# A change to a kernel

A Trainium2 kernel in raw Bass. Each change is traced through the code before it is run; then its result is given, and at the end why.

## The inputs

From the reference program:

~~~python
kernel_name = 'mk_cond_seq_d2_seqx_r4_d7c5d6'
~~~

The reference program's inputs, by name, type and shape:

~~~text
x: float32 [64, 64, 512]
itok_B_17_1546: int32 [64]
itok_B_1_2: int32 [64]
_lenS: int32 [64]
L0_cond_Wq: float32 [512, 512]
L0_cond_Wk: float32 [512, 512]
L0_cond_Wv: float32 [512, 512]
L0_cond_Wp: float32 [512, 512]
L0_cond_bp: float32 [512]
L0_cond_cW1: float32 [512, 2048]
L0_cond_cb1: float32 [2048]
L0_cond_cW2: float32 [2048, 512]
L0_cond_cb2: float32 [512]
L0_cond_mW1: float32 [1024, 2048]
L0_cond_mb1: float32 [2048]
L0_cond_mW2: float32 [2048, 512]
L0_cond_mb2: float32 [512]
L1_cond_W_down: float32 [3, 512, 256]
L1_cond_b_down: float32 [3, 256]
L1_cond_W_up: float32 [3, 256, 512]
L1_cond_b_up: float32 [3, 512]
L1_cond_gamma: float32 [3, 512]
L1_cond_beta: float32 [3, 512]
~~~

## The kernel

This version passes the check below. Parts that the changes do not touch are left out, as marked.

~~~python
from contextlib import ExitStack
import concourse.bass as bass
from concourse import mybir
P = 128
F32 = mybir.dt.float32
F32R = mybir.dt.float32r
I32 = mybir.dt.int32
ALU = mybir.AluOpType
ACT = mybir.ActivationFunctionType
AX_X = mybir.AxisListType.X
B, S, D = 64, 64, 512
H = 4 * D
R, KD = 3, 256
TOK = 512
NT = B * S // TOK
BT = TOK // S
DC = D // P
JH = H // P
NP = TOK // P
SCALE = float(D) ** -0.5
LN_EPS = 1e-5
W1_STAGE, W1_RING, W2_RING = 4, 8, 2
W1_AHEAD = 4
QT, QA, QC, QM = DC, DC, JH, 2 * JH
Q_PRE = QT + QA + QC
Q_ITER = QT + QM + QA + QC
G_PRE = DC + DC + JH
G_ITER = DC + JH + DC + JH
LATE = B - BT
NG = 2 * R
NPAIR = B // 2 + 2 * ((R - 1) // 2)
NSLOT = 2 * NPAIR
UNROLL = 4
LOOPS = (NPAIR - 3) // UNROLL
CB1, MB1, BP, CB2, MB2 = 0, JH, 2 * JH, 2 * JH + DC, 2 * JH + 2 * DC
NBIAS = 2 * JH + 3 * DC
def program(nc, xT, xk, w1c, w1m, w2c, w2m, wqT, wkT, wvT, wp, bias, target, role,
            wd, wu, bd, bu, gamma, beta, out):
    wa_dram = nc.dram_tensor("wa_blocks", (2 * DC, P, D), F32).ap()
    z_dram = nc.dram_tensor("z_by_batch", (B, P, DC * S), F32).ap()
    ctx = ExitStack()
    with ctx:
        def sb(name, shape, dt=F32, on=ctx):
            return on.enter_context(nc.sbuf_tensor(name, shape, dt))
        def sem(name):
            return ctx.enter_context(nc.semaphore(name))
        def f32(ap):
            return ap.bitcast(F32)
        def hl(name, shape, on=ctx):
            return sb(name + "_hi", shape, F32R, on), sb(name + "_lo", shape, F32R, on)
# ... lines 51 to 69 left out
        t_hi, t_lo = hl("t", [P, DC, TOK], early)
        y_hi, y_lo = hl("y", [P, DC, TOK], early)
# ... lines 72 to 77 left out
            before = sb("before", [B, B], on=tile0)
# ... lines 79 to 90 left out
            rows_f = sb("rows_f", [R, KD + D], on=tile0)
            rows_hi, rows_lo = hl("rows", [R, KD + D], tile0)
# ... lines 93 to 99 left out
        w1_st = sb("w1_st", [P, W1_STAGE, D], on=main)
        w1_hi, w1_lo = hl("w1", [P, W1_RING, D], main)
        a_hi, a_lo = hl("a", [P, DC, TOK], main)
        c_hi, c_lo = hl("c", [P, DC, TOK], main)
# ... lines 104 to 140 left out
        def bank(name):
            return ctx.enter_context(nc.psum_tensor(name, [P, 512], F32))
        hb = [bank("hb0"), bank("hb1")]
        acc = [bank(f"acc{c}") for c in range(DC)]
        sp_bank = bank("scores")
        y_bank = bank("yb")
        def s_parts(bank):
            return bank[:, 0:2 * P].rearrange("p (h n) -> p h n", h=2)
        def pt_part(bank):
            return bank[:, 2 * P:3 * P]
        def y_parts(bank):
            return bank[:].rearrange("p (c h n) -> p c h n", c=2, h=2)
# ... lines 153 to 159 left out
        w1_hi_s, w1_lo_s = sem("w1_hi_split"), sem("w1_lo_split")
# ... lines 161 to 176 left out
        ohb_s, zero_p = sem("onehot_bias"), sem("p_exp_zeroed")
        qk_loaded = [sem(f"wq_wk_loaded{k}") for k in range(DC)]
        wv_loaded, wp_loaded = sem("wv_loaded"), sem("wp_loaded")
        qw_hi, qw_lo = sem("projection_hi"), sem("projection_lo")
        wa_mm, wa_out, wa_stored = sem("product_mm"), sem("product_out"), sem("product_stored")
        sort_in, sort_v, sort_mm, sorted_s = sem("roles_loaded"), sem("sort_vector"), sem("sort_mm"), sem("order_ready")
        l1_loaded, l1_hi, l1_lo = [sem("down_loaded"), sem("up_loaded")], sem("adapter_hi"), sem("adapter_lo")
        rows_loaded = sem("bias_rows_loaded")
        row_hi, row_lo, row_in = sem("bias_row_hi"), sem("bias_row_lo"), sem("bias_row_moved")
        gb_loaded, ones_s, mhalf_s = sem("gamma_beta_loaded"), sem("ones_ready"), sem("minus_half")
        zl = [sem(f"z_loaded{k}") for k in range(4)]
# ... lines 188 to 191 left out
        a_stored = [sem("first_stored0"), sem("first_stored1")]
        b_stored = [sem("second_stored0"), sem("second_stored1")]
        zb_rows = zb[:].rearrange("p b c s -> p (b c s)").rearrange("p (k n) -> p k n", k=DC)
        def bcol(col):
            return bias_sb[:, col:col + 1]
        block = ctx.enter_context(nc.Block())
        @block.sync
        def _(sp):
            for k in range(DC):
                sp.dma_start(xr[:, k, :], wqT[:, k, :]).then_inc(qk_loaded[k], 16)
                sp.dma_start(zb_rows[:, k, :], wkT[:, k, :]).then_inc(qk_loaded[k], 16)
            sp.dma_start(x_st[:], xT[0]).then_inc(x0_loaded, 16)
            sp.dma_start(wv_st[:], wvT).then_inc(wv_loaded, 16)
            sp.dma_start(role_i[:], role).then_inc(sort_in, 16)
            sp.dma_start(bias_sb[:], bias).then_inc(const_in, 16)
            sp.dma_start(tgt_i[:], target.to_broadcast([P, B])).then_inc(const_in, 16)
            sp.wait_ge(qw_lo, 2 * DC)
            sp.dma_start(zb_rows, wp).then_inc(wp_loaded, 16)
            for r in range(R):
                sp.dma_start(f32(brow[0:1, r, :]), f32(rows_hi[r:r + 1, :])).then_inc(row_in, 16)
                sp.dma_start(f32(brow[1:2, r, :]), f32(rows_lo[r:r + 1, :])).then_inc(row_in, 16)
            for k in range(2):
                sp.wait_ge(wa_out, DC * (k + 1))
                sp.dma_start(wa_dram[k * DC:(k + 1) * DC].rearrange("j p n -> p j n"), w1_st[:]).then_inc(wa_stored, 16)
            sp.wait_ge(wa_stored, 32)
            def load_w1(q, k, src, reuse=True):
                if reuse:
                    sp.wait_ge(w1_lo_s, q - (W1_STAGE - 1))
                sp.dma_start(w1_st[:, k % W1_STAGE, :], src).then_inc(w1_loaded[k % W1_STAGE], 16)
            def load_w2(n, k, src, reuse=True):
                if reuse:
                    sp.wait_ge(w2_lo_s, n - (W2_RING - 1))
                sp.dma_start(w2_st[:, k % W2_RING, :], src).then_inc(w2_loaded[k % W2_RING], 16)
            def head(q, n_end, src, w2_last, w2_next):
                for c in range(W1_AHEAD):
                    load_w1(q + c, c, src[c])
                    if w2_last is w2c:
                        load_w2(n_end - 3 + c, JH - 3 + c, w2_last[JH - 3 + c] if c < 3 else w2_next[0])
                    elif c % 2:
                        load_w2(n_end - 1 + c // 2, JH - 1 + c // 2, w2_last[JH - 1] if c == 1 else w2_next[0])
            def body_m(q, n):
                for k in range(W1_AHEAD, QM):
                    load_w1(q + k, k, w1m[k])
                    if k % 2:
                        j = (k - W1_AHEAD) // 2 + 1
                        load_w2(n + j, j, w2m[j])
            def body_c(q, n):
                for k in range(W1_AHEAD, QC):
                    load_w1(q + k, k, w1c[k])
                    load_w2(n + k - 3, k - 3, w2c[k - 3], reuse=not (isinstance(n, int) and k - 3 < W2_RING))
# ... lines 242 to 261 left out
            def load_z(n, slot):
                for k, table in enumerate((first_t, second_t)):
                    b = sp.value_load(table[0:1, bass.ds(n, 1)], min_val=0, max_val=B - 1)
                    sp.dma_start(zs[:, slot, k, :, :].rearrange("p c s -> p (c s)"),
                                 z_dram[bass.ds(b, 1)].rearrange("o p f -> (o p) f")).then_inc(zl[slot], 16)
            def store_second(n, slot):
                b = sp.value_load(second_t[0:1, bass.ds(n, 1)], min_val=0, max_val=B - 1)
                dst = out[bass.ds(b, 1)].rearrange("o s d -> (o s) d")
                sp.wait_ge(yo_s, n + 1)
                sp.wait_ge(a_stored[slot], (n - slot) * 8 + 16)
                sp.dma_start(dst, yo[S:2 * S, slot, :]).then_inc(b_stored[slot], 16)
# ... lines 273 to 276 left out
            for n in range(4):
                load_z(n, n)
            sp.wait_ge(w1_lo_s, q + QM)
            sp.wait_ge(w2_lo_s, n_end)
            sp.dma_start(gam[:], gamma.to_broadcast([P, R, D])).then_inc(gb_loaded, 16)
# ... lines 282 to 285 left out
            def unit(m, u, load):
                if load:
                    sp.wait_ge(zl_s, m + 3)
                    load_z(m + 6, (u + 2) % 4)
                store_second(m, u % 2)
# ... lines 291 to 302 left out
        def _(pool):
            pool.dma_start(rows_f[:, 0:KD], bd).then_inc(rows_loaded, 16)
            pool.dma_start(rows_f[:, KD:KD + D], bu).then_inc(rows_loaded, 16)
            nc.gpsimd.memset(ident[:], 0.0).then_inc(pool_c, 1)
            nc.gpsimd.memset(before[:], 1.0).then_inc(pool_c, 1)
# ... lines 308 to 320 left out
            def load_xk(t, p):
                pool.dma_start(xk_st[:, p % 2, :], xk[bass.ds(t * NP + p, 1)].rearrange("o p d -> (o p) d")
                               ).then_inc(xk_loaded[p % 2], 16)
# ... lines 324 to 330 left out
            with pool.Fori(0, NT - 1) as i:
                for p in range(NP):
                    pool.wait_ge(xk_lo_s, i * NP + (NP + p - 1))
                    load_xk(i + 1, p)
                pool.wait_ge(x_lo_s, i * DC + 2 * DC)
# ... lines 336 to 349 left out
            def inverse_std(n, slot, reuse):
                pool.wait_ge(ve_s, n + 1)
                if reuse:
                    pool.wait_ge(yn_s, n - 1)
                nc.gpsimd.tensor_tensor(rstd[:, slot:slot + 1], veps[:, slot:slot + 1], mhalf[:],
                                        ALU.pow).then_inc(rstd_s, 1)
                pool.wait_ge(rstd_s, n + 1)
                nc.gpsimd.tensor_tensor(nbias[:, slot:slot + 1], negm[:, slot:slot + 1], rstd[:, slot:slot + 1],
                                        ALU.mult).then_inc(nb_s, 1)
            def store_first(n, slot):
                b = pool.value_load(first_t[0:1, bass.ds(n, 1)], min_val=0, max_val=B - 1)
                dst = out[bass.ds(b, 1)].rearrange("o s d -> (o s) d")
                pool.wait_ge(yo_s, n + 1)
                pool.dma_start(dst, yo[0:S, slot, :]).then_inc(a_stored[slot], 16)
            inverse_std(0, 0, False)
            inverse_std(1, 1, False)
            store_first(0, 0)
            with pool.Fori(0, LOOPS) as k:
                for u in range(UNROLL):
                    inverse_std(k * UNROLL + (2 + u), u % 2, True)
                    store_first(k * UNROLL + (1 + u), (1 + u) % 2)
            for n in range(LOOPS * UNROLL + 2, NPAIR):
                inverse_std(n, n % 2, True)
                store_first(n - 1, (n - 1) % 2)
            store_first(NPAIR - 1, (NPAIR - 1) % 2)
            for s in range(2):
                pool.wait_ge(a_stored[s], 16 * ((NPAIR + 1 - s) // 2))
        @block.scalar
        def _(act):
            for k in range(DC):
                act.wait_ge(qk_loaded[k], 32)
                nc.scalar.copy(t_hi[:, k, :], xr[:, k, :]).then_inc(qw_hi, 1)
                nc.scalar.copy(y_hi[:, k, :], zb_rows[:, k, :]).then_inc(qw_hi, 1)
            def split_w1(q, k):
                if isinstance(q, int) and q < 2 * DC:
                    act.wait_ge(wa_out, DC if q < DC else 2 * DC)
                else:
                    act.wait_ge(w1_loaded[k % W1_STAGE], (q - 2 * DC - k % W1_STAGE) * (16 // W1_STAGE) + 16)
                nc.scalar.copy(w1_hi[:, k % W1_RING, :], w1_st[:, k % W1_STAGE, :]).then_inc(w1_hi_s, 1)
            def split_w2(n, k):
                act.wait_ge(w2_loaded[k % W2_RING], (n - k % W2_RING) * (16 // W2_RING) + 16)
                act.wait_ge(acc_mm, n - 1)
                nc.scalar.copy(w2_hi[:, k % W2_RING, :], w2_st[:, k % W2_RING, :]).then_inc(w2_hi_s, 1)
            def split_x(t, c):
                if isinstance(t, int) and t == 0:
                    act.wait_ge(x0_loaded, 16)
                else:
                    act.wait_ge(x_loaded, t * 16)
                nc.scalar.copy(x_hi[:, c, :], x_st[:, c, :]).then_inc(x_hi_s, 1)
            def softmax(m):
                act.wait_ge(nmx_s, m + 1)
                for k in range(2):
                    r = slice(k * S, (k + 1) * S)
                    ins = nc.scalar.activation(pe_[r, r], s_sb[r, :], ACT.Exp, bias=nmx[r, :], scale=SCALE,
                                               accum_out=rs[r, :])
                ins.then_inc(exp_s, 1)
            def split_xk(m, p):
                act.wait_ge(xk_loaded[p % 2], (m - p % 2) * 8 + 16)
                nc.scalar.copy(xk_hi[:], xk_st[:, p % 2, :]).then_inc(xk_hi_s, 1)
            def split_pt(m, bank):
                act.wait_ge(pt_mm, m + 1)
                nc.scalar.copy(pt_hl[:, 0], pt_part(bank)).then_inc(pt_hi_s, 1)
            def split_y(m, p, h):
                act.wait_ge(y_sum, m * 2 + h + 1)
                nc.scalar.copy(y_hi[:, 2 * h:2 * h + 2, p * P:(p + 1) * P], y_sb[:, 2 * h:2 * h + 2]).then_inc(y_hi_s, 1)
            def attention(m, s):
                p = s // 4
                if s % 4 == 0:
                    softmax(m + p)
                if s % 4 == 1:
                    split_pt(m + p, sp_bank)
                    split_xk(m + p, p)
                if s % 4 == 2:
                    split_y(m + p, p, 0)
                    split_y(m + p, p, 1)
            def stage_a(g, q, pos):
                for c in range(DC):
                    act.wait_ge(h_mm, g + c + 1)
                    nc.scalar.activation(a_hi[:, c, :], hb[c % 2][:], ACT.Identity,
                                         bias=bcol(BP + c)).then_inc(h_hi_s, 1)
                    split_w1(q + c + W1_AHEAD, pos + c + W1_AHEAD)
            def gelu(g, j, col):
                act.wait_ge(h_mm, g + j + 1)
                act.wait_ge(h_lo_s, g + j - 1)
                nc.scalar.activation(h_hi[:, j % 2, :], hb[j % 2][:], ACT.Gelu, bias=bcol(col + j))
                nc.scalar.activation(hf[:, j % 2, :], hb[j % 2][:], ACT.Gelu,
                                     bias=bcol(col + j)).then_inc(h_hi_s, 1)
            def stage_c(g, q, pos, n, x_next):
                for j in range(JH):
                    split_w1(q + j + W1_AHEAD, pos + j + W1_AHEAD)
                    gelu(g, j, CB1)
                    split_w2(n + j + 1, j + 1)
                    if 4 <= j < 4 + DC:
                        split_x(x_next, j - 4)
# ... lines 444 to 456 left out
                            split_z(j - (JH - 2), j - (JH - 2))
            def split_l1(j):
                for load, w, j0 in ((0, wd_hi, 4), (1, wu_hi, 10)):
                    if j0 <= j < j0 + R:
                        act.wait_ge(l1_loaded[load], 16)
                        nc.scalar.copy(w[:, j - j0].rearrange("p k n -> p (k n)"), l1_st[:, j - j0, :]).then_inc(l1_hi, 1)
            def split_z(n, slot):
                if isinstance(n, int) and n < 2:
                    act.wait_ge(l1_lo, 2 * R)
                act.wait_ge(zl[slot], (n - slot) * 8 + 32)
                nc.scalar.copy(z_hi[:, slot].rearrange("p c (k s) -> p c k s", k=2),
                               zs[:, slot].rearrange("p k c s -> p c k s")).then_inc(zh_s, 1)
            def cms_hi(t):
                for c in range(DC):
                    act.wait_ge(cf_s, t * DC + c + 1)
                    nc.scalar.copy(c_hi[:, c, :], cf[:, c, :]).then_inc(c_hi_s, 1)
            for c in range(DC):
                split_x(0, c)
            for k in range(DC):
                split_w1(k, k)
            act.wait_ge(wv_loaded, 16)
            for c in range(DC):
                act.wait_ge(h_mm, c + 1)
                nc.scalar.copy(t_hi[:, c, :], hb[c % 2][:]).then_inc(h_hi_s, 1)
                if c == 0:
                    act.wait_ge(wp_loaded, 16)
                nc.scalar.copy(a_hi[:, c, :], wv_st[:, c, :]).then_inc(qw_hi, 1)
                nc.scalar.copy(c_hi[:, c, :], zb_rows[:, c, :]).then_inc(qw_hi, 1)
            act.wait_ge(zero_p, 1)
            softmax(0)
            for p in range(NP):
                split_pt(p, s_banks0[p % 2])
                split_xk(p, p)
                if p + 1 < NP:
                    softmax(p + 1)
                else:
                    for k in range(2):
                        split_w1(DC + k, DC + k)
                split_y(p, p, 0)
                split_y(p, p, 1)
            for k in range(2, DC):
                split_w1(DC + k, DC + k)
            stage_a(DC, QT, QT)
            act.wait_ge(row_in, 2 * R * 16)
            act.wait_ge(w2_loaded[0], 16)
            nc.scalar.copy(w2_hi[:, 0, :], w2_st[:, 0, :]).then_inc(w2_hi_s, 1)
            for j in range(JH):
                split_w1(QT + QA + j + W1_AHEAD, j + W1_AHEAD)
                gelu(2 * DC, j, CB1)
                if j == 0:
                    act.wait_ge(w2_loaded[1], 16)
                    nc.scalar.copy(w2_hi[:, 1, :], w2_st[:, 1, :]).then_inc(w2_hi_s, 1)
                else:
                    split_w2(j + 1, j + 1)
                if 4 <= j < 4 + DC:
                    split_x(1, j - 4)
            with act.Fori(0, NT - 1) as i:
                g = i * G_ITER + G_PRE
                q = i * Q_ITER + Q_PRE
                n = i * (2 * JH) + JH
                for c in range(DC):
                    for e in ((), (0, 1), (2,), (3,))[c]:
                        act.wait_ge(cf_s, i * DC + e + 1)
                        nc.scalar.copy(c_hi[:, e, :], cf[:, e, :]).then_inc(c_hi_s, 1)
                    act.wait_ge(h_mm, g + c + 1)
                    nc.scalar.copy(t_hi[:, c, :], hb[c % 2][:]).then_inc(h_hi_s, 1)
                    split_w1(q + c + W1_AHEAD, c + W1_AHEAD)
                stage_m(g + DC, q + QT, QT, n, i * NP + NP)
# ... lines 525 to 529 left out
            def gelu_pair(n, slot):
                act.wait_ge(d_mm, n + 1)
                nc.scalar.activation(hs[:, slot, :], d_ps[slot][:, 0:KD], ACT.Gelu).then_inc(gelu_s, 1)
            def normalise(n, slot):
                act.wait_ge(nb_s, n + 1)
                nc.scalar.activation(yn[:, slot, :], u_ps[slot][:], ACT.Identity, bias=nbias[:, slot:slot + 1],
                                     scale=rstd[:, slot:slot + 1]).then_inc(yn_s, 1)
            def unit(n, u, z, d, norm):
                act.wait_ge(ht_mm, n + 1)
                nc.scalar.copy(ht_hi[:, u % 2, :], ht_ps[u % 2][:, 0:KD]).then_inc(ht_hi_s, 1)
                early = isinstance(n, int) and n == 1
                if early:
# ... lines 542 to 554 left out
            with act.Fori(0, LOOPS) as k:
                for u in range(UNROLL):
                    unit(k * UNROLL + (2 + u), 2 + u, True, True, True)
            for n in range(LOOPS * UNROLL + 2, NPAIR):
                unit(n, n % 4, n + 3 < NPAIR, n + 1 < NPAIR, True)
            normalise(NPAIR - 1, (NPAIR - 1) % 2)
        @block.vector
        def _(dve):
            nc.vector.memset(pe_[:], 0.0).then_inc(zero_p, 1)
            nc.vector.memset(ones[:], 1.0).then_inc(const_s, 1)
            dve.wait_ge(pool_c, 7)
            nc.vector.tensor_copy(ident_r[:], ident[:]).then_inc(const_s, 1)
            def split_projection(n, lo, hi, src):
                dve.wait_ge(qw_hi, n + 1)
                nc.vector.tensor_tensor(lo, src, f32(hi), ALU.subtract).then_inc(qw_lo, 1)
            nc.vector.memset(ones2f[:], 1.0).then_inc(ones_s, 1)
            dve.wait_ge(ones_s, 1)
            nc.vector.tensor_copy(ones2[:], ones2f[:]).then_inc(ones_s, 1)
            dve.wait_ge(rows_loaded, 32)
            nc.vector.tensor_copy(rows_hi[:], rows_f[:]).then_inc(row_hi, 1)
            dve.wait_ge(row_hi, 1)
            nc.vector.tensor_tensor(rows_lo[:], rows_f[:], f32(rows_hi[:]), ALU.subtract).then_inc(row_lo, 1)
            for k in range(DC):
                split_projection(2 * k, t_lo[:, k, :], t_hi[:, k, :], xr[:, k, :])
                split_projection(2 * k + 1, y_lo[:, k, :], y_hi[:, k, :], zb_rows[:, k, :])
            def product(m):
                dve.wait_ge(wa_mm, m + 1)
                if m == DC:
                    dve.wait_ge(w1_lo_s, DC)
                    dve.wait_ge(wa_stored, 16)
                k = m % DC
                nc.vector.tensor_copy(w1_st[:, :, k * P:(k + 1) * P],
                                      acc[k][:].rearrange("p (j n) -> p j n", j=DC)).then_inc(wa_out, 1)
            def onehot_bias():
                dve.wait_ge(const_in, 32)
                nc.vector.tensor_copy(tgt_f[:], tgt_i[:]).then_inc(const_s, 1)
                dve.wait_ge(const_s, 3)
                for c in range(DC):
                    nc.vector.tensor_scalar(ohb[:, c, :], tgt_f[:], iota_p[:, c:c + 1], bcol(CB2 + c),
                                            ALU.is_equal, ALU.add).then_inc(ohb_s, 1)
            did = [0]
            def link(ins):
                did[0] += 1
                ins.then_inc(sort_v, 1)
                dve.wait_ge(sort_v, did[0])
            def sort_groups():
                dve.wait_ge(sort_in, 16)
                link(nc.vector.tensor_copy(role_f[:], role_i[:]))
                link(nc.vector.tensor_scalar(role_f[:], role_f[:], 0.0, float(R - 1), ALU.max, ALU.min))
                link(nc.vector.tensor_copy(batch_f[:, 0:1], iota_p[0:B, 0:1]))
                link(nc.vector.memset(batch_f[:, 1:2], 1.0))
                link(nc.vector.tensor_copy(batch_f[:, 2:3], role_f[:]))
                link(nc.vector.tensor_scalar(group_f[:], batch_f[:, 0:1], float(LATE), float(R), ALU.is_ge, ALU.mult))
                link(nc.vector.tensor_tensor(group_f[:], group_f[:], role_f[:], ALU.add))
                link(nc.vector.tensor_scalar(onehot[:], iota_f[0:B, 0:NG], group_f[:], None, ALU.is_equal))
            def sort_slots():
                dve.wait_ge(sort_mm, 2)
                for r in range(NG):
# ... lines 613 to 621 left out
                link(nc.vector.tensor_scalar(slot1[:], iota_f[0:B, :], rank[:], None, ALU.is_equal))
            def sort_pairs():
                dve.wait_ge(sort_mm, 3)
                link(nc.vector.tensor_copy(slots[:].rearrange("o v n k -> o (v n k)"), y_bank[0:1, 64:64 + 3 * NSLOT]))
# ... lines 626 to 633 left out
                nc.vector.tensor_copy(second_t[:], pick[:, 2]).then_inc(sorted_s, 1)
            def split_w1(q, k):
                dve.wait_ge(w1_hi_s, q + 1)
                nc.vector.tensor_tensor(w1_lo[:, k % W1_RING, :], w1_st[:, k % W1_STAGE, :],
                                        f32(w1_hi[:, k % W1_RING, :]), ALU.subtract).then_inc(w1_lo_s, 1)
            def split_w2(n, k):
                dve.wait_ge(w2_hi_s, n + 1)
                nc.vector.tensor_tensor(w2_lo[:, k % W2_RING, :], w2_st[:, k % W2_RING, :],
                                        f32(w2_hi[:, k % W2_RING, :]), ALU.subtract).then_inc(w2_lo_s, 1)
            def split_x(t, c):
                dve.wait_ge(x_hi_s, t * DC + c + 1)
                nc.vector.tensor_tensor(x_lo[:, c, :], x_st[:, c, :], f32(x_hi[:, c, :]),
                                        ALU.subtract).then_inc(x_lo_s, 1)
            def row_max(m, bank):
                dve.wait_ge(s_mm, m + 1)
                parts = s_parts(bank).rearrange("p h n -> p n h")
                for k in range(2):
                    r = slice(k * S, (k + 1) * S)
                    ins = nc.vector.reduce_sum(s_sb[r, :], parts[r, r, :], AX_X)
                ins.then_inc(s_sum, 1)
                dve.wait_ge(s_sum, m + 1)
                nc.vector.reduce_max(mx[:], s_sb[:], AX_X).then_inc(mx_s, 1)
                dve.wait_ge(mx_s, m + 1)
                nc.vector.tensor_scalar(nmx[:], mx[:], -SCALE, None, ALU.mult).then_inc(nmx_s, 1)
            def normalise_p(m):
                dve.wait_ge(exp_s, m + 1)
                nc.vector.reciprocal(rinv[:], rs[:]).then_inc(rinv_s, 1)
                dve.wait_ge(rinv_s, m + 1)
                nc.vector.tensor_scalar(pn[:], pe_[:], rinv[:], None, ALU.mult).then_inc(pn_s, 1)
            def split_xk(m, p):
                dve.wait_ge(xk_hi_s, m + 1)
                nc.vector.tensor_tensor(xk_lo[:], xk_st[:, p % 2, :], f32(xk_hi[:]),
                                        ALU.subtract).then_inc(xk_lo_s, 1)
            def split_pt(m, bank):
                dve.wait_ge(pt_hi_s, m + 1)
                nc.vector.tensor_tensor(pt_hl[:, 1], pt_part(bank), f32(pt_hl[:, 0]), ALU.subtract).then_inc(pt_lo_s, 1)
            def sum_y(m, h, bank):
                dve.wait_ge(y_mm, m * 2 + h + 1)
                nc.vector.reduce_sum(y_sb[:, 2 * h:2 * h + 2], y_parts(bank).rearrange("p c h n -> p c n h"),
                                     AX_X).then_inc(y_sum, 1)
            def split_y(m, p, h):
                dve.wait_ge(y_hi_s, m * 2 + h + 1)
                half = (slice(None), slice(2 * h, 2 * h + 2), slice(p * P, (p + 1) * P))
                nc.vector.tensor_tensor(y_lo[half], y_sb[:, 2 * h:2 * h + 2], f32(y_hi[half]),
                                        ALU.subtract).then_inc(y_lo_s, 1)
            def attention(m, s):
                p = s // 4
                if s % 4 == 0:
                    row_max(m + p, sp_bank)
                    normalise_p(m + p)
                if s % 4 == 1:
                    split_pt(m + p, sp_bank)
                    split_xk(m + p, p)
                if s % 4 == 2:
                    split_y(m + p, p, 0)
                    sum_y(m + p, 1, y_bank)
                    split_y(m + p, p, 1)
            def t_lo_half(g, c):
                dve.wait_ge(h_hi_s, g + c + 1)
                nc.vector.tensor_tensor(t_lo[:, c, :], hb[c % 2][:], f32(t_hi[:, c, :]),
                                        ALU.subtract).then_inc(h_lo_s, 1)
            def stage_a(g, q, pos, between=None):
                for c in range(DC):
                    dve.wait_ge(h_hi_s, g + c + 1)
                    nc.vector.scalar_tensor_tensor(out=a_lo[:, c, :], in0=hb[c % 2][:], scalar=bcol(BP + c),
                                                   in1=f32(a_hi[:, c, :]), op0=ALU.add,
                                                   op1=ALU.subtract).then_inc(h_lo_s, 1)
                    split_w1(q + c + W1_AHEAD, pos + c + W1_AHEAD)
                    if between and c:
                        between(c - 1)
                if between:
                    between(DC - 1)
            def h_lo_half(g, j):
                dve.wait_ge(h_hi_s, g + j + 1)
                nc.vector.tensor_tensor(h_lo[:, j % 2, :], hf[:, j % 2, :], f32(h_hi[:, j % 2, :]),
                                        ALU.subtract).then_inc(h_lo_s, 1)
            def stage_c(g, q, pos, n, x_next, more={}):
                for j in range(JH):
                    split_w1(q + j + W1_AHEAD, pos + j + W1_AHEAD)
                    h_lo_half(g, j)
                    split_w2(n + j + 1, j + 1)
                    if 4 <= j < 4 + DC:
                        split_x(x_next, j - 4)
                    if j in more:
                        more[j]()
# ... lines 719 to 736 left out
            def split_l1(j):
                for w_hi, w_lo, j0, at in ((wd_hi, wd_lo, 4, 0), (wu_hi, wu_lo, 10, R)):
                    if j0 <= j < j0 + R:
                        r = j - j0
                        dve.wait_ge(l1_hi, at + r + 1)
                        nc.vector.tensor_tensor(w_lo[:, r].rearrange("p k n -> p (k n)"), l1_st[:, r, :],
                                                f32(w_hi[:, r]).rearrange("p k n -> p (k n)"),
                                                ALU.subtract).then_inc(l1_lo, 1)
            def split_z(n, slot):
                dve.wait_ge(zh_s, n + 1)
                nc.vector.tensor_tensor(z_lo[:, slot].rearrange("p c (k s) -> p c k s", k=2),
                                        zs[:, slot].rearrange("p k c s -> p c k s"),
                                        f32(z_hi[:, slot]).rearrange("p c (k s) -> p c k s", k=2),
                                        ALU.subtract).then_inc(zl_s, 1)
            def batches(ap):
                return ap.rearrange("p (b s) -> p b s", s=S)
            def cms_f32(t, c, n_end):
                if c == 0:
                    dve.wait_ge(acc_mm, n_end)
                oh = ohb[:, c, bass.ds(t * BT, BT)]
                nc.vector.tensor_tensor(batches(cf[:, c, :]), batches(acc[c][:]),
                                        oh.unsqueeze(2).to_broadcast([P, BT, S]),
                                        ALU.add).then_inc(cf_s, 1)
            def add_x(t, c):
                dve.wait_ge(cf_s, t * DC + c + 1)
                dve.wait_ge(xr_loaded, t * 16 + 16)
                nc.vector.tensor_tensor(xr[:, c, :], xr[:, c, :], cf[:, c, :], ALU.add).then_inc(xr_sum, 1)
            def cms_lo(t, c):
                dve.wait_ge(c_hi_s, t * DC + c + 1)
                nc.vector.tensor_tensor(c_lo[:, c, :], cf[:, c, :], f32(c_hi[:, c, :]),
                                        ALU.subtract).then_inc(c_lo_s, 1)
            def z_chunk(t, c, n_end):
                if c == 0:
                    dve.wait_ge(acc_mm, n_end)
                    dve.wait_ge(xr_sum, t * DC + DC)
                nc.vector.scalar_tensor_tensor(out=zt[:, c % 2, :], in0=acc[c][:], scalar=bcol(MB2 + c),
                                               in1=xr[:, c, :], op0=ALU.add, op1=ALU.add).then_inc(zt_s, 1)
                dve.wait_ge(zt_s, t * DC + c + 1)
                nc.vector.tensor_scalar(zb[:, :, c, :], batches(zt[:, c % 2, :]), 0.0, 1.0,
                                        ALU.max, ALU.min).then_inc(z_ready, 1)
            for c in range(DC):
                split_x(0, c)
            for m in range(DC):
                product(m)
            for k in range(DC):
                split_w1(k, k)
            for c in range(DC):
                t_lo_half(0, c)
                split_projection(2 * DC + 2 * c, a_lo[:, c, :], a_hi[:, c, :], wv_st[:, c, :])
                split_projection(2 * DC + 2 * c + 1, c_lo[:, c, :], c_hi[:, c, :], zb_rows[:, c, :])
            row_max(0, s_banks0[0])
            normalise_p(0)
            product(DC)
            for p in range(NP):
                split_pt(p, s_banks0[p % 2])
                split_xk(p, p)
                if p + 1 < NP:
                    row_max(p + 1, s_banks0[(p + 1) % 2])
                    normalise_p(p + 1)
                    product(DC + p + 1)
                else:
                    for k in range(2):
                        split_w1(DC + k, DC + k)
                for h in range(2):
                    sum_y(p, h, y_banks0[h])
                    split_y(p, p, h)
                if p == 1:
                    sort_groups()
            for k in range(2, DC):
                split_w1(DC + k, DC + k)
            stage_a(DC, QT, QT)
            split_w2(0, 0)
            stage_c(2 * DC, QT + QA, 0, 0, 1, {2: onehot_bias, 6: sort_slots, 12: sort_pairs})
            dve.wait_ge(ohb_s, DC)
            with dve.Fori(0, NT - 1) as i:
                g = i * G_ITER + G_PRE
                q = i * Q_ITER + Q_PRE
                n = i * (2 * JH) + JH
                t_lo_half(g, 0)
                split_w1(q + W1_AHEAD, W1_AHEAD)
                cms_f32(i, 0, n)
                cms_f32(i, 1, n)
                cms_lo(i, 0)
                t_lo_half(g, 1)
                split_w1(q + 1 + W1_AHEAD, 1 + W1_AHEAD)
                cms_f32(i, 2, n)
                cms_lo(i, 1)
                t_lo_half(g, 2)
                split_w1(q + 2 + W1_AHEAD, 2 + W1_AHEAD)
                cms_f32(i, 3, n)
                cms_lo(i, 2)
                t_lo_half(g, 3)
                split_w1(q + 3 + W1_AHEAD, 3 + W1_AHEAD)
                cms_lo(i, 3)
                stage_m(g + DC, q + QT, QT, n, i, i * NP + NP)
                qa, ga = q + QT + QM, g + DC + JH
                stage_a(ga, qa, QT + QM, between=lambda c: z_chunk(i, c, n + JH))
                stage_c(ga + DC, qa + QA, 0, n + JH, i + 2)
            g, q, n = (NT - 1) * G_ITER + G_PRE, (NT - 1) * Q_ITER + Q_PRE, (NT - 1) * 2 * JH + JH
# ... lines 836 to 842 left out
            def stats(n, slot):
                dve.wait_ge(u_mm, n + 1)
                nc.vector.bn_stats(st6[:], u_ps[slot][:]).then_inc(st_s, 1)
            def moments(n, slot):
                nc.vector.bn_aggr(mv[:], st6[:]).then_inc(mv_s, 1)
                dve.wait_ge(mv_s, n + 1)
                nc.vector.tensor_scalar(negm[:, slot:slot + 1], mv[:, 0:1], -1.0, None, ALU.mult)
                nc.vector.tensor_scalar(veps[:, slot:slot + 1], mv[:, 1:2], LN_EPS, None, ALU.add).then_inc(ve_s, 1)
# ... lines 851 to 863 left out
            def unit(n, u, z, tail, scale, reuse):
# ... lines 865 to 870 left out
                nc.vector.tensor_tensor(ht_lo[:, u % 2, :], ht_ps[u % 2][:, 0:KD], f32(ht_hi[:, u % 2, :]),
                                        ALU.subtract).then_inc(ht_lo_s, 1)
                if tail:
                    moments(n - 1, (u - 1) % 2)
# ... lines 875 to 893 left out
            stats(NPAIR - 1, (NPAIR - 1) % 2)
            dve.wait_ge(st_s, NPAIR)
            dve.wait_ge(ve_s, NPAIR - 1)
            moments(NPAIR - 1, (NPAIR - 1) % 2)
            for n in (NPAIR - 2, NPAIR - 1):
                scale_shift(n, n % 2, True)
        @block.tensor
        def _(pe):
            def mm3(ps, w, x, first, last):
                nc.tensor.matmul(ps, w[0], x[0], start=first, stop=False)
                nc.tensor.matmul(ps, w[0], x[1], start=False, stop=False)
                return nc.tensor.matmul(ps, w[1], x[0], start=False, stop=last)
            def chunk(pair, k, cols):
                return [half[:, k, cols] for half in pair]
            ALL = slice(0, TOK)
            def w1_block(k, c):
                cols = slice(c * P, (c + 1) * P)
                return w1_hi[:, k % W1_RING, cols], w1_lo[:, k % W1_RING, cols]
            def product(m):
                lhs, rhs = ((t_hi, t_lo), (y_hi, y_lo)) if m < DC else ((a_hi, a_lo), (c_hi, c_lo))
                rows = slice((m % DC) * P, (m % DC + 1) * P)
                if m == DC:
                    pe.wait_ge(wa_out, DC)
                for k in range(DC):
                    if m % DC == 0:
                        pe.wait_ge(qw_lo, m // DC * 2 * DC + 2 * k + 2)
                    ins = mm3(acc[m % DC][:], chunk(lhs, k, rows), chunk(rhs, k, ALL), k == 0, k == DC - 1)
                ins.then_inc(wa_mm, 1)
            def sort_counts():
                pe.wait_ge(sort_v, 8)
                nc.tensor.matmul(y_bank[0:B, 0:NG], before[:], onehot[:], start=True, stop=True).then_inc(sort_mm, 1)
                nc.tensor.matmul(y_bank[0:B, NG:2 * NG], ones[:], onehot[:], start=True, stop=True).then_inc(sort_mm, 1)
            def sort_gather():
                pe.wait_ge(sort_v, 8 + 2 * NG + 1 + (NG - 1) + 4)
                for v in range(3):
                    ins = nc.tensor.matmul(y_bank[0:1, 64 + v * NSLOT:64 + (v + 1) * NSLOT], batch_f[:, v:v + 1],
                                           slot1[:], start=True, stop=True)
                ins.then_inc(sort_mm, 1)
            def project(g, c, w, x, first=None):
                if first is not None:
                    pe.wait_ge(w1_lo_s, first)
                else:
                    pe.wait_ge(h_lo_s, g + c - 1)
                for k in range(DC):
                    ins = mm3(hb[c % 2][:], w1_block(w + c, k), chunk(x, k, ALL), k == 0, k == DC - 1)
                ins.then_inc(h_mm, 1)
            def half_step(pos, bank, kq, x, first, last, ready=None):
                for k in range(DC):
                    if ready is not None and k in (0, DC - 1):
                        pe.wait_ge(h_lo_s, ready - (k == 0))
                    ins = mm3(hb[bank][:], w1_block(pos + kq, k), chunk(x, k, ALL), first and k == 0, last and k == DC - 1)
                if last:
                    ins.then_inc(h_mm, 1)
            def second_layer(g_next, j, free=None):
                pe.wait_ge(h_lo_s, g_next)
                if free is not None:
                    pe.wait_ge(*free)
                for c in range(DC):
                    cols = slice(c * P, (c + 1) * P)
                    ins = mm3(acc[c][:], (w2_hi[:, j % W2_RING, cols], w2_lo[:, j % W2_RING, cols]),
                              (h_hi[:, j % 2, :], h_lo[:, j % 2, :]), j == 0, j == JH - 1)
                ins.then_inc(acc_mm, 1)
            def scores(m, p, bank):
                cols = slice(p * P, (p + 1) * P)
                wide = s_parts(bank)
                rest = wide[:, 1]
                for k in range(DC):
                    if k:
                        nc.tensor.matmul(rest, t_lo[:, k, cols], x_hi[:, k, cols], start=False, stop=False)
                    ins = nc.tensor.matmul(wide, t_hi[:, k, cols], x_hl[:, :, k, cols], start=k == 0,
                                           stop=k == DC - 1)
                    if k == 0:
                        nc.tensor.matmul(rest, t_lo[:, k, cols], x_hi[:, k, cols], start=False, stop=False)
                ins.then_inc(s_mm, 1)
            def turn_p(m, bank):
                pe.wait_ge(pn_s, m + 1)
                nc.tensor.transpose(pt_part(bank), pn[:], ident[:]).then_inc(pt_mm, 1)
            def values(m, h, bank):
                if h == 0:
                    pe.wait_ge(pt_lo_s, m + 1)
                    pe.wait_ge(xk_lo_s, m + 1)
                    if not isinstance(m, int) or m:
                        pe.wait_ge(y_lo_s, m * 2)
                elif bank is y_bank:
                    pe.wait_ge(y_sum, m * 2 + 1)
                wide = y_parts(bank)
                for c in range(2):
                    cols = slice((2 * h + c) * P, (2 * h + c + 1) * P)
                    nc.tensor.matmul(wide[:, c], xk_hi[:, cols], pt_hl[:], start=True, stop=False)
                    ins = nc.tensor.matmul(wide[:, c, 1], xk_lo[:, cols], pt_hl[:, 0], start=False, stop=True)
                ins.then_inc(y_mm, 1)
            def attention(m, s, before_second_layer):
                p = s // 4
                if before_second_layer:
                    if s % 4 == 2:
                        values(m + p, 0, y_bank)
                    return
                if s % 4 == 0:
                    scores(m + p, p, sp_bank)
                if s % 4 == 1:
                    turn_p(m + p, sp_bank)
                if s % 4 == 2:
                    values(m + p, 1, y_bank)
            def stage_c(g, free, more={}):
                for j in range(JH):
                    half_step(0, j % 2, j, (a_hi, a_lo), True, True, g if j == 0 else None)
                    if j:
                        second_layer(g + j, j - 1, free if j == 1 else None)
                    if j in more:
                        more[j]()
            def stage_m(g, pos, t, pair, flush=None):
                pe.wait_ge(h_lo_s, g - 1)
                half_step(pos, 0, 0, (a_hi, a_lo), True, False)
                if flush:
                    flush()
                pe.wait_ge(h_lo_s, g)
                half_step(pos, 1, 2, (a_hi, a_lo), True, False)
                pe.wait_ge(c_lo_s, t * DC + DC)
                half_step(pos, 0, 1, (c_hi, c_lo), False, True)
                if pair is not None:
                    attention(pair, 0, False)
                half_step(pos, 1, 3, (c_hi, c_lo), False, True)
                second_layer(g + 1, 0, (cf_s, t * DC + DC))
                if pair is not None:
                    attention(pair, 1, False)
                for j in range(2, JH):
                    half_step(pos, j % 2, 2 * j, (a_hi, a_lo), True, False)
                    half_step(pos, j % 2, 2 * j + 1, (c_hi, c_lo), False, True)
                    if pair is not None:
                        attention(pair, j, True)
                    second_layer(g + j, j - 1)
                    if pair is not None:
                        attention(pair, j, False)
            for m in range(DC):
                product(m)
            pe.wait_ge(x_lo_s, DC)
            for c in range(DC):
                project(0, c, 0, (x_hi, x_lo), first=c + 1 if c < 2 else None)
            pe.wait_ge(h_lo_s, DC)
            scores(0, 0, s_banks0[0])
            product(DC)
            for p in range(NP):
                turn_p(p, s_banks0[p % 2])
                if p + 1 < NP:
                    scores(p + 1, p + 1, s_banks0[(p + 1) % 2])
                    product(DC + p + 1)
                for h in range(2):
                    values(p, h, y_banks0[h])
            pe.wait_ge(y_lo_s, 2 * NP)
            for c in range(DC):
                project(DC, c, QT, (y_hi, y_lo), first=QT + c + 1 if c < 2 else None)
            stage_c(2 * DC, None, {4: sort_counts, 10: sort_gather})
            with pe.Fori(0, NT - 1) as i:
                g = i * G_ITER + G_PRE
                pe.wait_ge(x_lo_s, i * DC + 2 * DC)
                project(g, 0, 0, (x_hi, x_lo))
                second_layer(g, JH - 1)
                for c in range(1, DC):
                    project(g, c, 0, (x_hi, x_lo))
                stage_m(g + DC, QT, i, i * NP + NP)
                ga = g + DC + JH
                pe.wait_ge(y_lo_s, i * (2 * NP) + 4 * NP)
                project(ga, 0, QT + QM, (y_hi, y_lo))
                second_layer(ga, JH - 1)
                for c in range(1, DC):
                    project(ga, c, QT + QM, (y_hi, y_lo))
                stage_c(ga + DC, (zt_s, i * DC + DC))
            g = (NT - 1) * G_ITER + G_PRE
            stage_m(g, 0, NT - 1, None, flush=lambda: second_layer(g, JH - 1))
# ... lines 1063 to 1066 left out
            def pair_role(n):
                return pe.value_load(role_t[0:1, bass.ds(n, 1)], min_val=0, max_val=R - 1)
            def rows(ap, r):
                return ap[:, bass.ds(r, 1)].rearrange("p o n -> p (o n)")
            def down(n, u):
                r = pair_role(n)
                pe.wait_ge(zl_s, n + 1)
                ps = d_ps[u % 2][:, 0:KD]
                nc.tensor.matmul(ps, ones2[:], rows(brow[:, :, 0:KD], r), start=True, stop=False)
                for k in range(DC):
                    w = [rows(half[:, :, k, :], r) for half in (wd_hi, wd_lo)]
                    ins = mm3(ps, (z_hi[:, u % 4, k, :], z_lo[:, u % 4, k, :]), w, False, k == DC - 1)
                ins.then_inc(d_mm, 1)
            def turn(n, u, reuse):
                r = pair_role(n)
                pe.wait_ge(gelu_s, n + 1)
                for k in range(KD // P):
                    ins = nc.tensor.transpose(ht_ps[u % 2][:, k * P:(k + 1) * P], hs[:, u % 2, k * P:(k + 1) * P],
                                              ident[:])
                ins.then_inc(ht_mm, 1)
                ps = u_ps[u % 2]
                if reuse:
# ... lines 1089 to 1097 left out
            def up(n, u, r):
                pe.wait_ge(ht_lo_s, n + 1)
                for k in range(KD // P):
                    w = [rows(half[:, :, k, :], r) for half in (wu_hi, wu_lo)]
                    cols = slice(k * P, (k + 1) * P)
                    ins = mm3(u_ps[u % 2][:], (ht_hi[:, u % 2, cols], ht_lo[:, u % 2, cols]), w, False,
                              k == KD // P - 1)
                ins.then_inc(u_mm, 1)
            def unit(n, u, d, reuse):
                r = turn(n, u, reuse)
                if d:
                    down(n + 1, u + 1)
                up(n, u, r)
# ... lines 1111 to 1118 left out
def kernel(**inputs):
# ... lines 1120 to 1122 left out
    a = {k.removeprefix("L0_cond_").removeprefix("L1_cond_"): np.asarray(v) for k, v in inputs.items()}
    def rows(w):
        return w.reshape(-1, P, w.shape[-1]).transpose(1, 0, 2)
    def blocks(w):
        k, n = w.shape
        return w.reshape(k // D, DC, P, n // P, P).transpose(3, 0, 2, 1, 4).reshape(-1, P, D)
# ... lines 1129 to 1152 left out
    args = [nc.dram_tensor(n, v.shape, mybir.dt.from_np(v.dtype), kind="ExternalInput").ap() for n, v in arrays.items()]
    out = nc.dram_tensor("out", (B, S, D), F32, kind="ExternalOutput").ap()
# ... lines 1155 to 1158 left out
~~~

## The check

Each version is built for the chip and then run in the instruction-level simulator with its race detector on. The run must end, and the outputs must be finite and agree with the reference within bounds. A version can fail by a data race, a semaphore race, a deadlock, NaN or inf, wrong values, a read of memory that it has not written, or a refusal by the build. The simulator fills memory that was never written with NaN and refuses most reads of bytes that still belong to an earlier tile.

## Change 1, to the kernel above

~~~diff
--- before.py
+++ after.py
@@ -207,6 +207,7 @@
             sp.dma_start(tgt_i[:], target.to_broadcast([P, B])).then_inc(const_in, 16)
             sp.wait_ge(qw_lo, 2 * DC)
             sp.dma_start(zb_rows, wp).then_inc(wp_loaded, 16)
+            sp.wait_ge(row_lo, 1)
             for r in range(R):
                 sp.dma_start(f32(brow[0:1, r, :]), f32(rows_hi[r:r + 1, :])).then_inc(row_in, 16)
                 sp.dma_start(f32(brow[1:2, r, :]), f32(rows_lo[r:r + 1, :])).then_inc(row_in, 16)
@@ -380,6 +381,14 @@
                 act.wait_ge(qk_loaded[k], 32)
                 nc.scalar.copy(t_hi[:, k, :], xr[:, k, :]).then_inc(qw_hi, 1)
                 nc.scalar.copy(y_hi[:, k, :], zb_rows[:, k, :]).then_inc(qw_hi, 1)
+            def product(m):
+                act.wait_ge(wa_mm, m + 1)
+                if m == DC:
+                    act.wait_ge(w1_lo_s, DC)
+                    act.wait_ge(wa_stored, 16)
+                k = m % DC
+                nc.scalar.copy(w1_st[:, :, k * P:(k + 1) * P],
+                               acc[k][:].rearrange("p (j n) -> p j n", j=DC)).then_inc(wa_out, 1)
             def split_w1(q, k):
                 if isinstance(q, int) and q < 2 * DC:
                     act.wait_ge(wa_out, DC if q < DC else 2 * DC)
@@ -472,6 +481,8 @@
                     nc.scalar.copy(c_hi[:, c, :], cf[:, c, :]).then_inc(c_hi_s, 1)
             for c in range(DC):
                 split_x(0, c)
+            for m in (1, 3):
+                product(m)
             for k in range(DC):
                 split_w1(k, k)
             act.wait_ge(wv_loaded, 16)
@@ -487,13 +498,16 @@
             for p in range(NP):
                 split_pt(p, s_banks0[p % 2])
                 split_xk(p, p)
+                if p:
+                    split_y(p - 1, p - 1, 0)
+                    split_y(p - 1, p - 1, 1)
                 if p + 1 < NP:
                     softmax(p + 1)
-                else:
-                    for k in range(2):
-                        split_w1(DC + k, DC + k)
-                split_y(p, p, 0)
-                split_y(p, p, 1)
+                product(DC + p)
+            for k in range(2):
+                split_w1(DC + k, DC + k)
+            split_y(NP - 1, NP - 1, 0)
+            split_y(NP - 1, NP - 1, 1)
             for k in range(2, DC):
                 split_w1(DC + k, DC + k)
             stage_a(DC, QT, QT)
@@ -570,19 +584,11 @@
             nc.vector.memset(ones2f[:], 1.0).then_inc(ones_s, 1)
             dve.wait_ge(ones_s, 1)
             nc.vector.tensor_copy(ones2[:], ones2f[:]).then_inc(ones_s, 1)
-            dve.wait_ge(rows_loaded, 32)
-            nc.vector.tensor_copy(rows_hi[:], rows_f[:]).then_inc(row_hi, 1)
-            dve.wait_ge(row_hi, 1)
-            nc.vector.tensor_tensor(rows_lo[:], rows_f[:], f32(rows_hi[:]), ALU.subtract).then_inc(row_lo, 1)
             for k in range(DC):
                 split_projection(2 * k, t_lo[:, k, :], t_hi[:, k, :], xr[:, k, :])
                 split_projection(2 * k + 1, y_lo[:, k, :], y_hi[:, k, :], zb_rows[:, k, :])
-            def product(m):
-                dve.wait_ge(wa_mm, m + 1)
-                if m == DC:
-                    dve.wait_ge(w1_lo_s, DC)
-                    dve.wait_ge(wa_stored, 16)
-                k = m % DC
+            def product(k):
+                dve.wait_ge(wa_mm, k + 1)
                 nc.vector.tensor_copy(w1_st[:, :, k * P:(k + 1) * P],
                                       acc[k][:].rearrange("p (j n) -> p j n", j=DC)).then_inc(wa_out, 1)
             def onehot_bias():
@@ -776,7 +782,11 @@
                                         ALU.max, ALU.min).then_inc(z_ready, 1)
             for c in range(DC):
                 split_x(0, c)
-            for m in range(DC):
+            dve.wait_ge(rows_loaded, 32)
+            nc.vector.tensor_copy(rows_hi[:], rows_f[:]).then_inc(row_hi, 1)
+            dve.wait_ge(row_hi, 1)
+            nc.vector.tensor_tensor(rows_lo[:], rows_f[:], f32(rows_hi[:]), ALU.subtract).then_inc(row_lo, 1)
+            for m in (0, 2):
                 product(m)
             for k in range(DC):
                 split_w1(k, k)
@@ -786,27 +796,25 @@
                 split_projection(2 * DC + 2 * c + 1, c_lo[:, c, :], c_hi[:, c, :], zb_rows[:, c, :])
             row_max(0, s_banks0[0])
             normalise_p(0)
-            product(DC)
             for p in range(NP):
                 split_pt(p, s_banks0[p % 2])
                 split_xk(p, p)
                 if p + 1 < NP:
                     row_max(p + 1, s_banks0[(p + 1) % 2])
+                if p:
+                    split_y(p - 1, p - 1, 0)
+                    split_y(p - 1, p - 1, 1)
+                if p + 1 < NP:
                     normalise_p(p + 1)
-                    product(DC + p + 1)
-                else:
-                    for k in range(2):
-                        split_w1(DC + k, DC + k)
                 for h in range(2):
                     sum_y(p, h, y_banks0[h])
-                    split_y(p, p, h)
-                if p == 1:
-                    sort_groups()
-            for k in range(2, DC):
+            split_y(NP - 1, NP - 1, 0)
+            split_y(NP - 1, NP - 1, 1)
+            for k in range(DC):
                 split_w1(DC + k, DC + k)
             stage_a(DC, QT, QT)
             split_w2(0, 0)
-            stage_c(2 * DC, QT + QA, 0, 0, 1, {2: onehot_bias, 6: sort_slots, 12: sort_pairs})
+            stage_c(2 * DC, QT + QA, 0, 0, 1, {1: sort_groups, 3: onehot_bias, 6: sort_slots, 12: sort_pairs})
             dve.wait_ge(ohb_s, DC)
             with dve.Fori(0, NT - 1) as i:
                 g = i * G_ITER + G_PRE
@@ -909,16 +917,18 @@
             def w1_block(k, c):
                 cols = slice(c * P, (c + 1) * P)
                 return w1_hi[:, k % W1_RING, cols], w1_lo[:, k % W1_RING, cols]
-            def product(m):
-                lhs, rhs = ((t_hi, t_lo), (y_hi, y_lo)) if m < DC else ((a_hi, a_lo), (c_hi, c_lo))
-                rows = slice((m % DC) * P, (m % DC + 1) * P)
-                if m == DC:
+            def product_rows(m, k, lhs, rhs):
+                rows = slice(m * P, (m + 1) * P)
+                ins = mm3(acc[m][:], chunk(lhs, k, rows), chunk(rhs, k, ALL), k == 0, k == DC - 1)
+                if k == DC - 1:
+                    ins.then_inc(wa_mm, 1)
+            def product2(m):
+                if m == 0:
                     pe.wait_ge(wa_out, DC)
                 for k in range(DC):
-                    if m % DC == 0:
-                        pe.wait_ge(qw_lo, m // DC * 2 * DC + 2 * k + 2)
-                    ins = mm3(acc[m % DC][:], chunk(lhs, k, rows), chunk(rhs, k, ALL), k == 0, k == DC - 1)
-                ins.then_inc(wa_mm, 1)
+                    if m == 0:
+                        pe.wait_ge(qw_lo, 2 * DC + 2 * k + 2)
+                    product_rows(m, k, (a_hi, a_lo), (c_hi, c_lo))
             def sort_counts():
                 pe.wait_ge(sort_v, 8)
                 nc.tensor.matmul(y_bank[0:B, 0:NG], before[:], onehot[:], start=True, stop=True).then_inc(sort_mm, 1)
@@ -1024,19 +1034,21 @@
                     second_layer(g + j, j - 1)
                     if pair is not None:
                         attention(pair, j, False)
-            for m in range(DC):
-                product(m)
+            for k in range(DC):
+                pe.wait_ge(qw_lo, 2 * k + 2)
+                for m in range(DC):
+                    product_rows(m, k, (t_hi, t_lo), (y_hi, y_lo))
             pe.wait_ge(x_lo_s, DC)
             for c in range(DC):
                 project(0, c, 0, (x_hi, x_lo), first=c + 1 if c < 2 else None)
             pe.wait_ge(h_lo_s, DC)
             scores(0, 0, s_banks0[0])
-            product(DC)
+            product2(0)
             for p in range(NP):
                 turn_p(p, s_banks0[p % 2])
                 if p + 1 < NP:
                     scores(p + 1, p + 1, s_banks0[(p + 1) % 2])
-                    product(DC + p + 1)
+                    product2(p + 1)
                 for h in range(2):
                     values(p, h, y_banks0[h])
             pe.wait_ge(y_lo_s, 2 * NP)
~~~

### Trace

1. The hunks in order.
 - SP: a `row_lo` >= 1 wait before the `brow` DMAs.
 - ACT: a new `product(m)` copying `acc[k]` to `w1_st` (waits `wa_mm`, `w1_lo_s`, `wa_stored`; increments `wa_out`).
 - ACT prologue: products 1 and 3 before `split_w1(0..3)`.
 - ACT page loop: `split_y(p-1)` delayed one page, `product(DC + p)` on ACT, `split_w1(4,5)` and `split_y(3)` after the loop.
 - DVE: `rows_hi`/`rows_lo` split moved after `split_x(0, c)`; `product(k)` only for 0 and 2.
 - DVE page loop: no products, delayed `split_y`, `split_w1(4..7)` after it, `sort_groups` at j=1 and `onehot_bias` at j=3 of `stage_c`.
 - PE: `product_rows` with k outside and m inside for the first product; `product2` for the second.

2. Bias rows. Does SP read `rows_hi`/`rows_lo` before they are written? The split waits `rows_loaded` 32, which two Pool DMAs with no earlier wait raise. `row_lo` follows DVE's own wait `row_hi` >= 1, so `sp.wait_ge(row_lo, 1)` covers both buffers. DVE reaches it after `split_x(0, c)`, needing `x_hi_s` from ACT and `x0_loaded` from a DMA that SP issued before its first wait. No cycle.

3. First product on PE. For k=0..3 it waits `qw_lo` >= 2, 4, 6, 8, then runs `mm3(acc[m])` for m=0..3. Four groups are open together. Does one `start` clear another's bits? The Trainium skill's PSUM page makes the zero region one 2 KiB bank by quadrants, and `acc0..acc3` are separate [P, 512] fp32 banks. Each group has k==0 as start and k==3 as last. `wa_mm` becomes 1, 2, 3, 4 in m order.

4. First evacuation. DVE copies `acc[0]` after `wa_mm` 1 and `acc[2]` after 3; ACT copies `acc[1]` after 2 and `acc[3]` after 4. A reader at `wa_mm` 1 may run beside PE writing `acc[1]`, which is another bank; DVE and ACT read different banks too. The writes are `w1_st[:, :, k*128:(k+1)*128]`, disjoint columns of [P, 4, 512]. ACT reading PSUM and writing fp32 SBUF is legal, and both APs are [P, 4, 128].

5. `wa_out` now has two writers. Can a wait be met by a mixed set? The waits are 4 and 8 only. Value 4 needs all four first-phase copies, unless a fifth increment arrives early. The fifth is ACT's product(4), behind `wa_mm` 5; PE raises that only after `pe.wait_ge(wa_out, DC)`. Value 8 needs all eight. No wait stands on 1 to 3, so the DVE/ACT order is immaterial.

6. Reads of `w1_st`. ACT `split_w1(0..3)` waits `wa_out` 4, covering DVE's two writes; DVE follows through `w1_hi_s`. ACT product(4) overwrites it: `w1_lo_s` >= 4 means both split readers finished, and `wa_stored` >= 16 means the first store has read it. SP issues that store after `wa_out` 4, `qw_lo` 8 and `row_lo` 1, none of which depends on product(4). Products 5 to 7 are behind it on the same queue.

7. `product2(0)`: `wa_out` 4 frees all four acc banks; `qw_lo` 10, 12, 14, 16 come from ACT's `a_hi`/`c_hi` copies and DVE's splits, both before the page loop. The later m need no wait on ACT, since their banks were also freed at 4.

8. Page loop for deadlock.
 - p=0. ACT: pt 0, xk 0, softmax 1 (`nmx_s` 2), product 4 (`wa_mm` 5). DVE: pt 0, xk 0, row_max 1 (`s_mm` 2), normalise 1 (`exp_s` 2), sum_y 0. PE: turn 0, scores 1, product2(1), values 0. DVE needs softmax 1, which ACT issues before product 4.
 - p=1. PE: turn 1 (`pn_s` 2), scores 2, product2(2), then values 1 with `y_lo_s` >= 2. DVE: pt 1, xk 1, row_max 2 (`s_mm` 3, already issued before values 1), split_y 0 (`y_hi_s` 1, 2). ACT: pt 1, xk 1, then split_y 0 on `y_sum` 1, 2, made at p=0. Softmax 2 follows and feeds normalise 2. It closes.
 - p=3. ACT: split_y 2 on `y_sum` 5, 6 from DVE p=2; product 7 on `wa_mm` 8 from PE p=2. DVE: split_y 2, then sum_y 3 on `y_mm` 7, 8. PE values 3 needs `y_lo_s` 6. After the loop ACT `split_w1(4)` waits `wa_out` 8, made by its own product 7, then split_y 3 on `y_sum` 7, 8; DVE follows with `y_lo_s` 8. No cycle.

9. Is `y_sb` overwritten by sum_y(p) while page p-1 is being split? DVE issues split_y(p-1, 0) and (p-1, 1) first, each behind `y_hi_s`, so ACT's reads are complete; sum_y(p) waits `y_mm`, which PE raises in values(p, 0) only after `y_lo_s` >= 2p, so DVE's own reads are complete too. PE's rewrite of the y banks at values(p, 0) waits `y_lo_s` >= 2p, past sum_y(p-1, 1). The second half in the prologue rests on the same wait.

10. The softmax buffers with row_max moved ahead of split_y. row_max(2) writes `s_sb`, `mx`, `nmx` after normalise_p(1), which waited `exp_s` 2, so ACT's softmax 1 reads are over. softmax(2) writes `pe_`/`rs` after `nmx_s` 3, behind normalise_p(1)'s reads. normalise_p(2) writes `pn` after DVE's split_pt(1), which implies `pt_mm` 2. `pt_hl` and `xk_hi` for page 1 are written after `pt_mm` 2, and turn 1 follows values 0 on PE, whose matmuls complete in program order by the Trainium skill's TensorE page.

11. The score banks: scores(2) rewrites bank 0 after PE waited `pt_lo_s` 1 in values 0, hence after both pt readers. The assignment of `s_banks0`/`y_banks0` is left out; their last readers are behind `y_lo_s` 8, which PE waits before projecting again.

12. Acc reuse in `stage_c` has `free=None`, and DVE's program order no longer covers the second evacuation. What orders ACT's product(7) read before `second_layer` writes `acc[c]`? PE first passes `w1_lo_s` >= QT+1 = 5, which needs `w1_hi_s` 5, which needs ACT's `wait_ge(wa_out, 8)`. All four reads are complete by then. The later w1 blocks 6 and 7 are split on DVE before `stage_a`, so `h_lo_s` 5 and 6 cover them.

13. Sorting. `did` still runs groups, slots, pairs, so `sort_v` 8 and 8+12+1+5+4=30 keep their meaning. DVE does sort_groups at j=1; PE waits `sort_v` 8 at j=4; DVE waits `sort_mm` 2 at j=6. PE's j=4 needs only `h_lo_s` g+4, from DVE j=3. `sort_counts` writes `y_bank` long after its last sum. The insides of sort_slots and sort_pairs are left out but follow unchanged. `onehot_bias` at j=3 has `const_in` 32 and is used after `ohb_s` DC.

14. Weighing. No fault was followed to a failure. The riskiest new access is ACT's read of `acc` in the second phase against `second_layer`, closed by `act.wait_ge(wa_out, DC if q < DC else 2 * DC)` through `w1_lo_s` 5. Next is the two-writer `wa_out`, closed by the waits standing only at 4 and 8. What remains is the left-out layout of the aliased buffers. The forecast is a pass.

Verdict before the run: it passes the check (chance of passing: 88 in 100).

### Result

The version passed the check.

## Why change 1 passed

A near version failed with a data race:

~~~text
RaceCondition: Single-core race (core 0)
WRITE(rows_hi) without proper synchronization with prior op READ(rows_hi) that updates bias_row_moved to 16, but this WRITE only waited on bias_row_moved >= 0. The prior op is SDMA packets on HWDGE queue of SP (qSPDynamicHW) engines 0,1,2,3,4,5,6,7,8,9,10,11,12,13,14,15 (#14 on engine 0).
Prior Instruction I-67 :  SP DMACopy out=[dt.float32@brow_set:[[2304, 1], [48, 16], [1, 48]]] in=[dt.float32@rows_hi_set:[[768, 1], [48, 16], [1, 48]]] queue=qSPDynamicHW mode=Copy oob_is_err=True cce_op=AluOpType.bypass single_packet=False ant_dge_precooked=False  update:S[bias_row_moved]+=16
[cut]
~~~

From that version to this one:

~~~diff
--- before.py
+++ after.py
@@ -208,4 +208,5 @@
             sp.wait_ge(qw_lo, 2 * DC)
             sp.dma_start(zb_rows, wp).then_inc(wp_loaded, 16)
+            sp.wait_ge(row_lo, 1)
             for r in range(R):
                 sp.dma_start(f32(brow[0:1, r, :]), f32(rows_hi[r:r + 1, :])).then_inc(row_in, 16)
~~~

The easiest place to break was the move of the bias-row split. Before the change, DVE wrote `rows_hi` and `rows_lo` ahead of its eight `split_projection` calls on the first product's operands. DVE's own wait on `row_hi` and its in-order queue therefore let SP's `sp.wait_ge(qw_lo, 2 * DC)` cover the rows as well. The change puts the split after those eight calls and after `split_x(0, c)`, so `qw_lo` at 8 says nothing about the rows.

`sp.wait_ge(row_lo, 1)` restores the order. `row_lo` is raised by the subtraction that writes `rows_lo`, which follows `dve.wait_ge(row_hi, 1)`, so both buffers are complete before SP issues the `brow` DMAs.

The near version lacks only that line. Its message names I-67, SP's DMA from `rows_hi` to `brow`, as the earlier read, and a WRITE of `rows_hi` that waited only on `bias_row_moved >= 0`. The writer's id is cut; it is likely DVE's `tensor_copy(rows_hi[:], rows_f[:])`. The rule comes from the code and the message: a wait on one semaphore covers only work ordered before its increment.

The other real risk, ACT reading `acc` in the second phase, is held by `wa_out` at 8 ahead of `split_w1(4)`.

On a chip. No chip run of this version is shown, and a pass in the simulator leaves that open.

The trace in hindsight. The forecast was right. Step 2 decided it, by tracing `row_lo` to both row buffers. It did not say that `sp.wait_ge(qw_lo, 2 * DC)` had been the earlier protection and that the move took it away, which is why the added line is essential. Steps 5, 6, 7 and 12 close the two-writer `wa_out` and the reuse of `acc`; recounted, the waits stand at 4 and 8, and step 13's `sort_v` sum is 30. Step 9's remark on the second half, like step 11, leans on the left-out assignment of `y_banks0` and `s_banks0`; the left-out buffer layout was also open. The pass settles these for the simulator only.

To carry over. When a producer is moved later on its engine, find each consumer on another queue that was ordered only through a semaphore raised after the old position, and check that a wait still orders it after the new position, for example one on the producer's own increment.
